# A change to a kernel

A Trainium2 kernel in raw Bass. Each change is traced through the code before it is run; then its result is given, and at the end why.

## The inputs

The reference program's inputs, by name, type and shape:

~~~text
x: float32 [8, 256, 64, 64]
L0_conv_w_qkv: float32 [768, 256, 1, 1]
L0_conv_w_dw: float32 [768, 1, 5, 5]
L0_conv_w_pw: float32 [768, 8, 1, 1]
L0_conv_w_proj: float32 [256, 512, 1, 1]
L1_conv_qkv_w: float32 [768, 256]
L1_conv_out_w: float32 [256, 256]
L1_conv_proj_lw: float32 [64, 64]
L1_conv_proj_lb: float32 [64]
~~~

## The kernel

This version passes the check below. Parts that the changes do not touch are left out, as marked.

~~~python
from contextlib import ExitStack
import concourse.bass as bass
from concourse import mybir
F32 = mybir.dt.float32
I32 = mybir.dt.int32
U32 = mybir.dt.uint32
ALU = mybir.AluOpType
ACT = mybir.ActivationFunctionType
AX = mybir.AxisListType
P = 128
C, HH, WW = 256, 64, 64
L = HH * WW
KT = C // P
PL, R = 16, 16
PW = R + 1
PAD = PW * PW
CH = 512
NCH = L // CH
NH, D = 4, 64
NBLK = L // D
TOPK = 6
D1 = D + 1
KVW = D + D1
NP = NBLK // 2
# ... lines 25 to 32 left out
D_ITEMS = KT * NCH
# ... lines 34 to 38 left out
TP = 16
# ... lines 40 to 49 left out
class Order:
    def __init__(self, eng, sem, base, total):
        self.eng, self.sem, self.base, self.total, self.n = eng, sem, base, total, 0
    def after(self, ins):
        self.n += 1
        ins.then_inc(self.sem, 1)
        self.eng.wait_ge(self.sem, self.base + self.n)
    def close(self):
        assert self.n == self.total, (self.n, self.total)
def build(nc, x, w0, taps, wp, w1, wo, lw, lb, consts, out, n_batch):
    with ExitStack() as ctx:
        def sb(name, shape, dt=F32):
            return ctx.enter_context(nc.sbuf_tensor(name, shape, dt))
        def sem(name):
            return ctx.enter_context(nc.semaphore(name))
        W0 = sb("W0", [P, KT, 3 * C])
        WP = sb("WP", [P, 4, C])
        W1 = sb("W1", [P, KT, NH, 3 * D])
        WO = sb("WO", [P, NH, C])
# ... lines 69 to 78 left out
        PS = ctx.enter_context(nc.psum_tensor("PS", [P, 8, CH], F32))
        kv_rows = nc.dram_tensor("kv_rows", (NBLK, D, D1), F32).ap()
# ... lines 81 to 83 left out
            def take(self, n):
                self.at += n
                assert self.at <= self.size, (self.at, self.size)
                return self.t[:, self.at - n:self.at]
# ... lines 88 to 105 left out
        NM = heads.take(2)
        DNQ = heads.take(6)
        RNQ = heads.take(6)
        MX8 = heads.take(8 * NH)
        l0 = Region(arena, ARENA)
        RAW = [l0.take(PL * PAD) for _ in range(3)]
        AGG = [l0.take(L), l0.take(L), RAW[1][:, 0:L]]
        IN = [l0.take(2 * PAD) for _ in range(3)]
        OUTG = [l0.take(2 * 256) for _ in range(3)]
        TW = [l0.take(2 * CH) for _ in range(2)]
        DW = [l0.take(8 * TAPS) for _ in range(2)]
        KTS = [l0.take(2 * P) for _ in range(2)]
        VTS = [l0.take(2 * (P + 1)) for _ in range(2)]
        WN, WD = [l0.take(P) for _ in range(2)], [l0.take(P) for _ in range(2)]
        DN = [l0.take(CH) for _ in range(2)]
        ADD0 = [AGG[1][:, k * CH:(k + 1) * CH] for k in range(2)]
# ... lines 122 to 127 stand in the diff
        KVD = FOLD[D:P, :].rearrange("p (m e) -> p m e", m=NBLK)
        KVQ = KVD
        ONA = l1.take(NP * P)
        SEL = ONA[0:D, 0:NH * NBLK]
        ROW = l1.take(2 * 8 * NBLK)
        QU = ROW[D:P, :]
        IDXR = ROW[0:1, :].bitcast(I32)
        gathered = l1.take(GD * 6 * KVW)
# ... lines 136 to 142 stand in the diff
        PT = [l1.take(TOPK * D) for _ in range(2)]
        XBM = PR[0][:, 0:KT * NBLK].rearrange("p (k n) -> p k n", k=KT)
        QB, KB, SC = PT[0][:, 0:4 * NBLK], PT[1][:, 0:4 * NBLK], PR[1][:, 0:4 * NBLK]
        COMP = l1.take(NH * NBLK)[0:D, :]
        IUF = l1.take(8 * NH)
        IDXF = l1.take(8 * NH)[0:D, :]
        IDX = l1.take(8 * NH)[0:D, :].bitcast(I32)
        IU = IUF[0:D, :].bitcast(U32)
        def chunk_of(tile, c):
            f = 2 * c
            oy, ox = f // 8, (f % 4) // 2
            return tile.rearrange("p (f r c) -> p f r c", f=PL, r=PW)[:, f:f + 2, oy:oy + R, ox:ox + R]
        def head_rows(tile, a):
            first = 32 * (a // 4) + a % 4
            return tile[first:first + 29:4, :]
        def raw_half(j, h):
# ... lines 159 to 173 left out
        s_st = [[sem(f"x_stored{kt}_{q}") for q in range(4)] for kt in range(KT)]
# ... lines 175 to 188 left out
        s_kv = sem("kv_summed")
        s_w2 = sem("kv_weights")
        s_qr = sem("q_relu")
        s_xp = sem("x_added_by_pool")
        s_xbm = sem("block_sums")
        s_qkb = sem("block_qk")
        s_qkc = sem("block_qk_copied")
        s_sc = sem("block_scores")
        s_idx = sem("block_indices")
        s_ir = [sem(f"indices_in_row{i}") for i in range(2)]
        s_zero1 = sem("zeros_set_layer1")
        s_qp = sem("qkv_tokens")
        s_sub = sem("max_subtracted")
        s_raw = sem("qkv_copied")
        s_exp = sem("features_exp")
        s_rc = sem("feature_sums")
# ... lines 205 to 213 stand in the diff
        s_cmp = sem("complement_stored")
        s_qu = [sem(f"q_in_upper_half{i}") for i in range(2)]
        s_gp = sem("gathered_by_pool")
        s_ga = sem("gathered_by_act")
        s_gd = sem("gathered_by_dve")
        s_s = sem("scores")
        s_nm = sem("scores_max")
        s_p = sem("scores_exp")
        s_t = sem("probs_turned")
        s_pt = sem("probs_stored")
        s_o = sem("attended")
        s_on = sem("normalised")
        s_cq = sem("kv_of_queries")
        s_kqa = sem("kv_of_queries_by_act")
        s_kqd = sem("kv_of_queries_by_dve")
        s_kvo = [sem(f"kv_written{i}") for i in range(2)]
# ... lines 230 to 244 left out
        LAST = (NBLK - 1) * KVW
        def settle(eng):
            eng.sem_inc(s_settled, 1)
        @block.sync
        def _(sp):
# ... lines 250 to 259 left out
            with sp.Fori(0, n_batch // 2) as pair:
                for half in range(2):
# ... lines 262 to 268 left out
                    def load_pair(n):
# ... lines 270 to 274 left out
                        if pr == 0:
                            settle(sp)
# ... lines 277 to 281 left out
                    def store_pair(n):
                        j, pr = n % 24 // 8, n % 8
                        i = conv_item(n)
                        if n == 24:
                            sp.wait_ge(s_xp, b * XADDS + 8)
                            settle(sp)
# ... lines 288 to 301 left out
                    for h in range(NH):
                        hd, hl = b * NH + h, h % 2
                        def q_to_upper(q):
                            if q < 2:
                                sp.wait_ge(s_tbe, hd * TP + 2 * q + 2)
                            else:
                                sp.wait_ge(s_s, hd * NP + 4 * (q - 1))
                            sp.dma_start(QU[:, q % 2 * CH:(q % 2 + 1) * CH], QO[hl][0:D, q * CH:(q + 1) * CH]
                                         ).then_inc(s_qu[q % 2], 16)
                        def kv_out(j):
                            sp.wait_ge(s_kvd, hd * 8 + j + 1)
                            sp.dma_start(kv_rows[8 * j:8 * j + 8].rearrange("m d e -> d m e"),
                                         KVD[:, 8 * j:8 * j + 8, :]).then_inc(s_kvo[j % 2], 16)
                        def kv_in(j):
                            sp.wait_ge(s_kvo[j % 2], hd * 64 + 16 * (j // 2 + 1))
                            sp.dma_start(FOLD[8 * j:8 * j + 8, :],
                                         kv_rows[8 * j:8 * j + 8].rearrange("m d e -> m (d e)")).then_inc(s_rel[j], 16)
                        if h >= 2:
# ... lines 320 to 345 stand in the diff
                            q_to_upper(q)
                    sp.wait_ge(s_tbe, (b + 1) * NH * TP)
                    settle(sp)
                    nxt = sp.snap((b + 1) % n_batch, min_val=0, max_val=n_batch - 1)
                    for kt in range(KT):
                        sp.dma_start(XN[:, kt, :], x[bass.ds(nxt, 1), kt].rearrange("o p n -> (o p) n")
                                     ).then_inc(s_ld, 16)
                    for kt in range(KT):
                        for q in range(4):
                            sp.wait_ge(s_xp, b * XADDS + 24 + 4 * kt + q + 1)
                            settle(sp)
                            sp.wait_ge(s_free[1], b * IT + 2 + count(ITEMS - D_ITEMS + 8 * kt + 2 * q + 1, 1))
                            cols = slice(q * L // 4, (q + 1) * L // 4)
                            sp.dma_start(out[bass.ds(b, 1), kt, :, cols].rearrange("o p n -> (o p) n"),
                                         X[:, kt, cols]).then_inc(s_st[kt][q], 16)
            for kt in range(KT):
# ... lines 362 to 365 left out
        def _(pool):
# ... lines 367 to 376 left out
            with pool.Fori(0, n_batch // 2) as pair:
                for half in range(2):
# ... lines 379 to 402 left out
                    for g in range(2):
                        for m in range(24):
                            toeplitz(24 * g + m)
                            if m == 9:
                                for k in range(3):
                                    pool.wait_ge(s_in[k], b * 512 + 32 * ((24 * g + 7 - k) // 3 + 1))
                                settle(pool)
                            if m >= 9 and m % 2:
                                chunk = chunk_of(RAW[0], (m - 9) // 2)
                                pool.tensor_scalar(chunk, chunk, 0.0, None, ALU.max).then_inc(s_qr, 1)
                        if g == 0:
                            wait_filled(pool, b, I_SUM1 + SUM_ITEMS[1] - 1)
                            settle(pool)
                            clear_halo(1)
                        for c in range(NCH):
                            add_to_x(8 * g + c, g * HALF_ITEMS + proj_item(c), planes(ADD0[c % 2]), x_planes(X, 0, c))
                    wait_filled(pool, b, L0_ITEMS - 1)
                    settle(pool)
                    pool.memset(kvb[:, :, 2 * D:KVW], 1.0)
                    pool.memset(SG[0][:, 0:1], 0.0).then_inc(s_zero1, 1)
# ... lines 423 to 444 stand in the diff
                                pool.load(pool_regs, pair_offsets(hl, p)[:, :, 0:3])
                                if p >= GD:
                                    pool.wait_ge(s_o, hd * NP + (p - GD + 1))
                                    settle(pool)
                                for j in range(6):
                                    off = pool.snap(pool_regs[j], min_val=0, max_val=LAST)
                                    last = pool.tensor_copy(G[p % GD][0:D, j // 3, j % 3, :],
                                                            KVB[0:D, bass.ds(off, KVW)])
                                last.then_inc(s_gp, 1)
                        for k in range(8):
                            i = 2 * k
                            add_to_x(16 + 8 * hp + k, L0_ITEMS + D_ITEMS * hp + i, ADD1[k % 2],
                                     X[:, i // 8, (i % 8) * CH:(i % 8 + 1) * CH])
                    wait_filled(pool, b, ITEMS - 1)
                    settle(pool)
        @block.tensor
        def _(pe):
            pe.wait_ge(s_w, 16 * 7)
            for h in range(NH):
# ... lines 464 to 466 left out
            for ot in range(KT):
                for h in range(NH):
                    last = nc.tensor.matmul(PS[:, 2 + ot, 0:1], lhsT=WO[0:D, h, ot * P:(ot + 1) * P],
                                            rhs=LB[0:D, :], start=(h == 0), stop=(h == NH - 1))
# ... lines 471 to 478 left out
            with pe.Fori(0, n_batch // 2) as pair:
                for half in range(2):
# ... lines 481 to 488 left out
                    for g in range(2):
# ... lines 490 to 543 left out
                        for j in range(3):
                            for c in range(NCH):
# ... lines 546 to 561 left out
                        attend_raw(NCH - 1)
# ... lines 563 to 565 left out
                        for c in range(NCH + 2):
                            if c < NCH:
# ... lines 568 to 582 left out
                    for h in range(NH):
                        for kt in range(KT):
                            last = nc.tensor.matmul(PS[:, 5, h * NBLK:(h + 1) * NBLK], lhsT=W1[:, kt, h, 0:2 * D],
                                                    rhs=XBM[:, kt, :], start=(kt == 0), stop=(kt == KT - 1))
                    last.then_inc(s_qkb, 1)
                    pe.wait_ge(s_qkc, b + 1)
                    settle(pe)
                    for h in range(NH):
                        cols = slice(h * NBLK, (h + 1) * NBLK)
                        last = nc.tensor.matmul(PS[0:D, 7, cols], lhsT=QB[0:D, cols], rhs=KB[0:D, cols],
                                                start=True, stop=True)
                    last.then_inc(s_sc, 1)
                    pe.wait_ge(s_zero1, b + 1)
                    for hp in range(2):
                        wait_emptied(pe, b, L0_ITEMS + D_ITEMS * hp - 1)
                        settle(pe)
                        for h in (2 * hp, 2 * hp + 1):
                            hd, hl = b * NH + h, h % 2
                            def turn(p):
# ... lines 602 to 608 stand in the diff
                                    pe.wait_ge(s_kvd, hd * 8 + p // 2 - 1)
# ... lines 610 to 628 stand in the diff
                                if p >= 2:
                                    pe.wait_ge(s_raw, hd * TP + p - 1)
                                for u in range(2):
                                    t = 2 * p + u
                                    for kt in range(KT):
                                        last = nc.tensor.matmul(
                                            PS[:, p % 2, u * 3 * D:(u + 1) * 3 * D], lhsT=XN[:, kt, t * P:(t + 1) * P],
                                            rhs=W1[:, kt, h, :], start=(kt == 0), stop=(kt == KT - 1))
                                last.then_inc(s_qp, 1)
                                if p >= 2:
                                    turn(p - 2)
                            turn(TP - 2)
                            turn(TP - 1)
                            pe.wait_ge(s_raw, (hd + 1) * TP)
                            pe.wait_ge(s_tbe, (hd + 1) * TP)
                            pe.wait_ge(s_kvd, (hd + 1) * 8)
                            settle(pe)
# ... lines 646 to 650 left out
                            def scores(p):
# ... lines 652 to 660 left out
                                settle(pe)
                                lower = QO[hl][0:D, p * P:(p + 1) * P]
                                upper = QU[:, p % 8 * P:(p % 8 + 1) * P]
                                for blk, side in ((0, 0), (1, 1), (1, 0), (0, 1)):
                                    rows = slice(D * side, D * (side + 1))
                                    cols = slice(D * blk, D * (blk + 1))
                                    last = nc.tensor.matmul(
                                        PS[D * blk:D * (blk + 1), 2 * (p % 2) + side, 0:3 * D],
                                        lhsT=(lower, upper)[side][:, cols], rhs=G[p % GD][rows, blk, :, 0:D],
# ... lines 670 to 687 left out
                            def complement(r, at, bank):
                                for k in range(8):
                                    for side in range(2):
                                        e = 16 * r + 8 * side + k
                                        if e < D1:
                                            last = nc.tensor.matmul(
                                                PS[D * side:D * (side + 1), bank, (at + k) * NBLK:(at + k + 1) * NBLK],
# ... lines 695 to 697 left out
                            def complements():
# ... lines 699 to 701 left out
                                settle(pe)
# ... lines 703 to 706 left out
                                settle(pe)
# ... lines 708 to 710 left out
                            def apply(p):
# ... lines 712 to 718 left out
                                at = p % 3 * 2 * D1
                                for i in range(3):
                                    for blk in range(2):
                                        nc.tensor.matmul(
                                            PS[D * blk:D * (blk + 1), 6 + t % 2, at:at + D1],
                                            lhsT=PT[p % 2][:, i * P + D * blk:i * P + D * (blk + 1)],
                                            rhs=G[p % GD][:, blk, i, D:KVW], start=(i == 0), stop=(i == 2))
                                for blk in range(2):
                                    n = 2 * p + blk
                                    last = nc.tensor.matmul(
                                        PS[D * blk:D * (blk + 1), 6 + t % 2, at + D1:at + 2 * D1],
                                        lhsT=QO[hl][D:P, n * D:(n + 1) * D], rhs=KVQ[:, n, :],
                                        start=True, stop=True)
                                last.then_inc(s_o, 1)
# ... lines 733 to 748 left out
                        pe.wait_ge(s_one, (b * NH + 2 * hp + 2) * NP)
                        for ot in range(KT):
                            for c in range(NCH):
                                i = L0_ITEMS + D_ITEMS * hp + NCH * ot + c
# ... lines 753 to 758 left out
                                if hp == 1 and NCH * ot + c in (9, 11):
                                    group_sum(b + 1, 0, (9, 11).index(NCH * ot + c))
        def empty_half(eng, e, b, g, copy, relu, weights, attend, project):
# ... lines 762 to 772 left out
            def turned(t, i):
                if i % 2 == e:
                    wait_filled(eng, b, i)
                    relu(KTS[t % 2], PS[:, i % 4, 0:2 * P])
                    copy(VTS[t % 2].rearrange("p (u n) -> p u n", u=2)[:, :, 0:P],
                         PS[:, i % 4, 2 * P:4 * P].rearrange("p (u n) -> p u n", u=2)).then_inc(s_free[e], 1)
            eng.wait_ge(s_zero, b * 6 + 5 + g)
            for j in range(3):
                for c in range(NCH):
                    i = base + I_QKV + 8 * j + c
                    if i % 2 == e:
                        wait_filled(eng, b, i)
                        copy(chunk_of(RAW[j], c), planes(PS[:, i % 4, :])).then_inc(s_free[e], 1)
# ... lines 786 to 789 left out
            conv(range(8, 24), copy)
            attend(0, NCH - 1)
# ... lines 792 to 794 left out
            for c in range(NCH + 2):
                if c < NCH:
# ... lines 797 to 799 left out
        def x_chunk(X, i):
            return X[:, i // NCH, (i % NCH) * CH:(i % NCH + 1) * CH]
        def norm_chunk(X, XN, layer, kt, q):
# ... lines 803 to 805 left out
            cols = slice(q * L // 4, (q + 1) * L // 4)
            return XN[:, kt, cols], X[:, kt, cols]
        @block.scalar
        def _(act):
            def copy(o, i):
                return nc.scalar.activation(o, i, ACT.Copy)
# ... lines 812 to 814 left out
            for h in range(NH):
                last = copy(WO[D:P, h, :], PS[D:P, h // 2, (h % 2) * C:(h % 2 + 1) * C])
# ... lines 817 to 823 left out
            with act.Fori(0, n_batch // 2) as pair:
                for half in range(2):
# ... lines 826 to 841 left out
                    for g in range(2):
# ... lines 843 to 853 left out
                        empty_half(act, 0, b, g, copy, relu, lambda src: None, denominators, project)
                    root(b, 1)
                    scale(1)
                    act.wait_ge(s_qkb, b + 1)
                    copy(QB[0:D, :], PS[0:D, 5, 0:4 * NBLK])
                    copy(KB[0:D, :], PS[D:P, 5, 0:4 * NBLK]).then_inc(s_qkc, 1)
                    act.wait_ge(s_zero1, b + 1)
                    for hp in range(2):
                        act.wait_ge(s_xp, b * XADDS + 16 + 8 * hp)
                        settle(act)
                        for h in (2 * hp, 2 * hp + 1):
                            hd, hl = b * NH + h, h % 2
                            def store_turned(p):
                                act.wait_ge(s_tb, hd * TP + p + 1)
                                copy(kvb[0:D, 4 * p:4 * p + 4, 0:D],
                                     PS[0:D, 2 + p % 2, 2 * P:4 * P].rearrange("p (m n) -> p m n", m=4))
                                nc.scalar.activation(QO[hl][:, p * 2 * P:(p + 1) * 2 * P], PS[:, 2 + p % 2, 0:2 * P],
# ... lines 871 to 883 stand in the diff
                                feat = sg[:, :, 1:4:2, :]
                                nc.scalar.activation(feat, feat, ACT.Exp).then_inc(s_exp, 1)
                            for p in range(TP - 3, TP):
                                store_turned(p)
                            def load_offsets(p):
                                act.load(act_regs, pair_offsets(hl, p)[:, :, 3:4])
                            def gather(p):
                                if p >= GD:
                                    act.wait_ge(s_o, hd * NP + (p - GD + 1))
                                for blk in range(2):
                                    off = act.snap(act_regs[blk], min_val=0, max_val=LAST)
                                    last = copy(G[p % GD][D:P, blk, 0, :], KVB[D:P, bass.ds(off, KVW)])
                                last.then_inc(s_ga, 1)
                            def exp(p):
                                act.wait_ge(s_nm, hd * NP + p + 1)
                                if p >= 2:
                                    act.wait_ge(s_t, hd * NP + p - 1)
                                nc.scalar.activation(
                                    PR[p % 2].rearrange("p (i s c) -> p s i c", i=3, s=2),
                                    PS[:, 2 * (p % 2):2 * (p % 2) + 2, 0:3 * D].rearrange("p s (i c) -> p s i c", i=3),
                                    ACT.Exp, bias=NM[:, p % 2:p % 2 + 1]).then_inc(s_p, 1)
                            def store_probs(p):
                                act.wait_ge(s_t, hd * NP + p + 1)
                                if p >= 2:
                                    act.wait_ge(s_o, hd * NP + p - 1)
                                copy(PT[p % 2], PS[:, 4 + p % 2, 0:TOPK * D]).then_inc(s_pt, 1)
                            def store_out(p):
                                x = p - TURN_LAG
                                copy(QO[hl][:, x * P:(x + 1) * P], PS[:, 4 + p % 2, 3 * P:4 * P]).then_inc(s_one, 1)
                            def store_complements():
                                for r in range(4):
# ... lines 915 to 924 stand in the diff
                                load_offsets(p)
                                gather(p)
                            for p in range(NP + 1):
                                if p == 1:
                                    store_complements()
                                if p >= 1:
                                    store_probs(p - 1)
                                if p + LEAD < NP:
                                    load_offsets(p + LEAD)
                                if p < NP:
                                    exp(p)
                                if p > TURN_LAG:
                                    store_out(p - 1)
                                if p + LEAD < NP:
                                    gather(p + LEAD)
                            act.wait_ge(s_ot, hd * 2 + 1)
                            left = NP - TURN_LAG
                            copy(QO[hl][:, left * P:(left + 4) * P], PS[:, 4, :]).then_inc(s_one, 4)
                            act.wait_ge(s_ot, hd * 2 + 2)
                            copy(QO[hl][:, (left + 4) * P:], PS[:, 5, 0:(TURN_LAG - 4) * P]).then_inc(s_one, TURN_LAG - 4)
                        for k in range(8):
                            chunk_for_pool(16 + 8 * hp + k, L0_ITEMS + D_ITEMS * hp + 2 * k, ADD1[k % 2],
                                           BIAS[:, k // 4:k // 4 + 1] if hp else 0.0)
                            if hp == 1 and k == 6:
                                root(b + 1, 0)
        @block.vector
        def _(dve):
            def copy(o, i):
                return nc.vector.tensor_copy(o, i)
            def relu(o, i):
                return nc.vector.tensor_scalar(o, i, 0.0, None, ALU.max)
            dve.wait_ge(s_wo, 2)
            nc.vector.tensor_copy(BIAS, PS[:, 2:4, 0]).then_inc(s_bias, 1)
# ... lines 958 to 964 stand in the diff
                return nc.vector.bn_stats(STATS[:, n // 8, n % 8, :], buf[:, n // 8, n % 8 * CH:(n % 8 + 1) * CH])
            def channel_moments(order, last):
                order.after(last)
                settle(dve)
                nc.vector.bn_aggr(mv[:, 0, :], STATS[:, 0])
                nc.vector.bn_aggr(mv[:, 1, :], STATS[:, 1]).then_inc(s_mv, 1)
            def deviations(order, bn, layer):
                dve.wait_ge(s_gm, bn * 4 + 2 * layer + 1)
                order.after(nc.vector.tensor_scalar(GM, PS[:, 6, 0:2 * KT], 1.0 / 8, None, ALU.mult))
                order.after(nc.vector.tensor_tensor(DEV, mv[:, :, 0], gm[:, :, 0], ALU.subtract))
                nc.vector.tensor_tensor(SQ, DEV, DEV, ALU.mult).then_inc(s_mv, 1)
            def variances(order, bn, layer):
                dve.wait_ge(s_gm, bn * 4 + 2 * layer + 2)
                order.after(nc.vector.scalar_tensor_tensor(out=VAR, in0=PS[:, 6, 8:8 + KT], scalar=1.0 / 8,
                                                           in1=gm[:, :, 1], op0=ALU.mult, op1=ALU.add))
                nc.vector.tensor_scalar(VAR, VAR, GN_EPS, None, ALU.add).then_inc(s_var, 1)
            def roots_inverse(order, bn, layer):
                dve.wait_ge(s_std, bn * 2 + layer + 1)
                order.after(nc.vector.reciprocal(RSTD, STD))
                order.after(nc.vector.tensor_tensor(NBIAS, gm[:, :, 0], RSTD, ALU.mult))
                nc.vector.tensor_scalar(NBIAS, NBIAS, -1.0, None, ALU.mult).then_inc(s_rstd, 1)
            first = Order(dve, s_dve, 0, MOMENTS)
# ... lines 987 to 994 left out
            with dve.Fori(0, n_batch // 2) as pair:
                for half in range(2):
                    b = dve.snap(2 * pair + half)
                    X, XN = BUF[half], BUF[1 - half]
                    order = Order(dve, s_dve, b * DVE_N + MOMENTS, DVE_N)
# ... lines 1000 to 1013 left out
                    for g in range(2):
                        def kv_weights(src):
                            dve.wait_ge(s_kv, b * 4 + 2 * g + src + 1)
                            order.after(nc.vector.tensor_copy(KSUM[:, src:src + 1], PS[:, 4 + src, P:P + 1]))
# ... lines 1018 to 1020 left out
                        def divide(src, c):
                            i = g * HALF_ITEMS + att_item(src, c)
                            dve.wait_ge(s_free[0], b * IT + 2 + count(i, 0))
                            order.after(nc.vector.reciprocal(DN[c % 2], DN[c % 2]))
                            wait_filled(dve, b, i + 1)
                            ps = PS[:, (i + 1) % 4, :]
                            if src == 0:
                                nc.vector.tensor_tensor(chunk_of(RAW[0], c), planes(ps), planes(DN[c % 2]),
                                                        ALU.mult).then_inc(s_free[1], 1)
                            else:
                                nc.vector.tensor_tensor(AGG[0][:, c * CH:(c + 1) * CH], ps, DN[c % 2],
# ... lines 1032 to 1041 left out
                        empty_half(dve, 1, b, g, copy, relu, kv_weights, divide, project)
                    plane_stats(1, NCH - 1)
                    for c in range(NCH - 3, NCH):
                        last = plane_stats(0, c)
                    channel_moments(order, last)
                    deviations(order, b, 1)
                    variances(order, b, 1)
                    roots_inverse(order, b, 1)
                    scale(1)
                    dve.wait_ge(s_xnd, b * 8 + 8)
                    nc.vector.tensor_reduce(XBM[:, 0, :], XN[:, 0, :].rearrange("p (m t) -> p m t", m=NBLK), AX.X,
                                            ALU.add)
                    dve.wait_ge(s_xna, b * 8 + 8)
                    nc.vector.tensor_reduce(XBM[:, 1, :], XN[:, 1, :].rearrange("p (m t) -> p m t", m=NBLK), AX.X,
                                            ALU.add).then_inc(s_xbm, 1)
                    dve.wait_ge(s_sc, b + 1)
                    order.after(copy(SC[0:D, :], PS[0:D, 7, 0:4 * NBLK]))
                    settle(dve)
                    for h in range(NH):
                        last = nc.vector.max(MX8[0:D, 8 * h:8 * h + 8], SC[0:D, h * NBLK:(h + 1) * NBLK])
                    order.after(last)
                    settle(dve)
                    for h in range(NH):
# ... lines 1065 to 1072 stand in the diff
                            if k == 0:
                                last = nc.vector.tensor_scalar(picked, IOTA, at, None, ALU.is_equal)
                            else:
                                last = nc.vector.scalar_tensor_tensor(out=picked, in0=IOTA, scalar=at, in1=picked,
                                                                      op0=ALU.is_equal, op1=ALU.add)
                        order.after(last)
                    for hp in range(2):
                        for h in (2 * hp, 2 * hp + 1):
                            hd, hl = b * NH + h, h % 2
                            torder = Order(dve, s_dveb, hd * 2 * TP, 2 * TP)
                            def sums(p):
                                dve.wait_ge(s_exp, hd * TP + p + 1)
                                feat = SG[p % 3].rearrange("p (u s d) -> p u s d", u=2, s=4)[:, :, 1:4:2, :]
                                part = slice(4 * (p % 3), 4 * (p % 3) + 4)
                                su = SU[:, part].rearrange("p (u s) -> p u s", u=2)
                                torder.after(nc.vector.tensor_reduce(su, feat, AX.X, ALU.add))
                                nc.vector.reciprocal(RC[:, part], SU[:, part]).then_inc(s_rc, 1)
                            def store_kv(q):
                                dve.wait_ge(s_tb, hd * TP + 2 * q + 2)
                                at = 6 - 2 * (q % 2)
                                blocks = KVD.rearrange("p (q j r) e -> p q j r e", j=4, r=2)[:, q]
                                for odd in range(2):
                                    last = copy(blocks[:, :, odd, :],
                                                PS[D:P, at + odd, 0:4 * D1].rearrange("p (j e) -> p j e", j=4))
                                last.then_inc(s_kvd, 1)
                            for p in range(TP):
                                if p >= 1:
                                    sums(p - 1)
                                dve.wait_ge(s_raw, hd * TP + p + 1)
# ... lines 1102 to 1104 left out
                                torder.after(nc.vector.tensor_reduce(mx, qk, AX.X, ALU.max))
# ... lines 1106 to 1109 left out
                            sums(TP - 1)
# ... lines 1111 to 1113 left out
                            if h == 0:
                                dve.wait_ge(s_selt, b + 1)
                                for k in range(NH):
# ... lines 1117 to 1123 left out
                            def gather(p):
                                if p >= GD:
                                    dve.wait_ge(s_o, hd * NP + (p - GD + 1))
                                for j in range(4):
                                    off = dve.snap(dve_regs[j], min_val=0, max_val=LAST)
                                    last = copy(G[p % GD][D:P, j // 2, 1 + j % 2, :], KVB[D:P, bass.ds(off, KVW)])
# ... lines 1130 to 1136 left out
                            def normalise(t):
                                n = min(3, NP - 3 * t)
                                o = PS[:, 6 + t % 2, 0:2 * n * D1].rearrange("p (j s c) -> p j s c", j=n, s=2)
                                dn = DNQ[:, 0:2 * n].rearrange("p (j s) -> p j s", j=n)
                                rn = RNQ[:, 0:2 * n].rearrange("p (j s) -> p j s", j=n)
                                dve.wait_ge(s_o, hd * NP + 3 * t + n)
                                vorder.after(nc.vector.tensor_tensor(dn.unsqueeze(3), o[:, :, :, D:D1], EPSV.unsqueeze(
                                    1).unsqueeze(3).broadcast_to([P, n, 2, 1]), ALU.add))
                                vorder.after(nc.vector.reciprocal(RNQ[:, 0:2 * n], DNQ[:, 0:2 * n]))
                                on = ONA[:, 3 * t * P:(3 * t + n) * P].rearrange("p (j s c) -> p j s c", j=n, s=2)
                                nc.vector.tensor_tensor(on, o[:, :, :, 0:D], rn.unsqueeze(3).broadcast_to([P, n, 2, D]),
                                                        ALU.mult).then_inc(s_on, 1)
                            def store_complements():
                                for r in range(5):
                                    dve.wait_ge(s_cq, hd * 5 + r + 1)
                                    if r < 4:
                                        last = copy(KVQ[:, :, 16 * r + 8:16 * r + 16],
                                                    PS[D:P, 4 + r, :].rearrange("p (e n) -> p n e", e=8))
# ... lines 1155 to 1164 stand in the diff
                                load_offsets(p)
                                gather(p)
                            for p in range(NP):
                                if p + LEAD < NP:
                                    load_offsets(p + LEAD)
                                maxima(p)
                                if p == 1:
                                    store_complements()
                                if p + LEAD < NP:
                                    gather(p + LEAD)
                                if p >= 5 and p % 3 == 2:
                                    normalise((p - 5) // 3)
                            for t in range((NP - 1 - 5) // 3 + 1, TRIOS):
                                normalise(t)
                            vorder.close()
                        for k in range(8):
# ... lines 1181 to 1183 left out
                            if hp == 0:
                                ins = nc.vector.tensor_tensor(xc, PS[:, i % 4, :], xc, ALU.add)
                            else:
                                ins = nc.vector.scalar_tensor_tensor(out=xc, in0=PS[:, i % 4, :],
                                                                     scalar=BIAS[:, i // NCH:i // NCH + 1], in1=xc,
# ... lines 1189 to 1195 left out
                            if hp == 1 and k == 3:
                                channel_moments(order, last)
                            elif hp == 1 and k == 4:
                                deviations(order, b + 1, 0)
                            elif hp == 1 and k == 5:
                                variances(order, b + 1, 0)
                            elif hp == 1 and k == 6:
                                roots_inverse(order, b + 1, 0)
                    order.close()
def kernel(**inputs):
# ... lines 1206 to 1229 left out
    w = np.asarray(inputs["L1_conv_qkv_w"]).reshape(3, NH, D, C)
    a["w1"] = w.transpose(3, 1, 0, 2).reshape(KT, P, NH, 3 * D).transpose(1, 0, 2, 3)
    a["wo"] = np.asarray(inputs["L1_conv_out_w"]).T.reshape(NH, D, C).transpose(1, 0, 2)
# ... lines 1233 to 1251 left out
~~~

## The check

Each version is built for the chip and then run in the instruction-level simulator with its race detector on. The run must end, and the outputs must be finite and agree with the reference within bounds. A version can fail by a data race, a semaphore race, a deadlock, NaN or inf, wrong values, a read of memory that it has not written, or a refusal by the build. The simulator fills memory that was never written with NaN and refuses most reads of bytes that still belong to an earlier tile. The race detector takes semaphore waits and drains, with what follows from them, as order. Queue order serves between TensorE's matmuls and transposes, except in the row-tile case below; on another engine it does not order a compute instruction's write after an earlier compute instruction's read, whatever the distance. It also counts as data races, when nothing orders them, two engines on one PSUM bank and 32-partition quadrant, reads included; two matmuls from different row tiles of one tiling mode into one bank and quadrant; and two Pool instructions in which different Q7 cores both read or both write the same 16 partitions, the cores being counted from each operand's start partition. A wait on an engine's compute instruction covers its earlier compute instructions. Most reads of SBUF or PSUM bytes last written under another tensor's name are refused, padding included.

## Change 1, to the kernel above

~~~diff
--- before.py
+++ after.py
@@ -122,6 +122,7 @@
         l1 = Region(arena, ARENA)
         KVB = l1.take(NBLK * KVW)
         kvb = KVB.rearrange("p (m n) -> p m n", m=NBLK)
+        twos = KVB.rearrange("p (t w n) -> p t w n", w=2, n=KVW)
         QO = [l1.take(L) for _ in range(2)]
         FOLD = l1.take(NBLK * D1)
         KVM = FOLD[0:D, :].rearrange("p (d e) -> p d e", d=D)
@@ -136,7 +137,6 @@
         G = [gathered[:, k * 6 * KVW:(k + 1) * 6 * KVW].rearrange("p (b i n) -> p b i n", b=2, i=3)
              for k in range(GD)]
         tokens = Region(gathered, GD * 6 * KVW)
-        VN = [tokens.take(8 * D1) for _ in range(2)]
         SG = [tokens.take(8 * D) for _ in range(3)]
         ADD1 = SG
         PR = [l1.take(TOPK * D) for _ in range(2)]
@@ -205,9 +205,8 @@
         s_nrm = sem("features_normalised")
         s_tb = sem("qk_turned")
         s_tbe = sem("qk_stored")
-        s_vd = [sem(f"v_spread{i}") for i in range(2)]
-        s_ones = sem("ones_set")
-        s_kd = [sem(f"k_in_upper_half{i}") for i in range(2)]
+        s_v2 = sem("v_in_both_halves")
+        s_kv2 = sem("kv_in_both_halves")
         s_kvd = sem("kv_of_blocks_stored")
         s_rel = [sem(f"kv_turned{i}") for i in range(8)]
         s_selt = sem("selection_turned")
@@ -320,26 +319,13 @@
                             sp.wait_ge(s_o, hd * NP - NP)
                         sp.dma_start(IDXR[:, hl * 8 * NBLK:(hl + 1) * 8 * NBLK].rearrange("o (n k) -> o n k", k=8),
                                      IDX[:, 8 * h:8 * h + 8]).then_inc(s_ir[hl], 16)
-                        def k_to_upper(j):
-                            sp.wait_ge(s_tbe, hd * TP + 2 * j + 2)
-                            sp.dma_start(kvb[D:P, 8 * j:8 * j + 8, 0:D],
-                                         kvb[0:D, 8 * j:8 * j + 8, 0:D]).then_inc(s_kd[j % 2], 16)
-                        for gr in range(4):
-                            sp.wait_ge(s_raw, hd * TP + 4 * (gr + 1))
-                            v = VN[gr % 2].rearrange("p (t n) -> p t n", t=8)[:, :, 0:D]
-                            blocks = kvb.rearrange("p (t u) n -> p t u n", u=2)[:, 8 * gr:8 * gr + 8]
-                            for u in range(2):
-                                for side in range(2):
-                                    sp.dma_start(blocks[D * side:D * (side + 1), :, u, D:2 * D],
-                                                 v[D * u:D * (u + 1)]).then_inc(s_vd[gr % 2], 16)
-                            for j in range(max(0, 2 * gr - 2), 2 * gr if gr < 3 else 8):
-                                if j >= 2:
-                                    kv_in(j - 2)
-                                k_to_upper(j)
-                                if j == 7:
-                                    q_to_upper(0)
-                                    q_to_upper(1)
-                                kv_out(j)
+                        for j in range(8):
+                            if j >= 2:
+                                kv_in(j - 2)
+                            if j == 3:
+                                q_to_upper(0)
+                                q_to_upper(1)
+                            kv_out(j)
                         kv_in(6)
                         kv_in(7)
                         for q in range(2, QUADS):
@@ -423,22 +409,36 @@
                     for hp in range(2):
                         for h in (2 * hp, 2 * hp + 1):
                             hd, hl = b * NH + h, h % 2
-                            if h:
-                                pool.wait_ge(s_o, hd * NP)
+                            def k_to_upper(p):
+                                pool.wait_ge(s_tbe, hd * TP + p + 1)
                                 settle(pool)
-                            for s in range(2):
-                                last = pool.memset(VN[s].rearrange("p (t n) -> p t n", t=8)[:, :, D:D1], 1.0)
-                            last.then_inc(s_ones, 1)
+                                for w in range(2):
+                                    last = pool.tensor_copy(twos[D:P, 2 * p:2 * p + 2, 1 - w, 0:D],
+                                                            twos[0:D, 2 * p:2 * p + 2, w, 0:D])
+                                last.then_inc(s_kv2, 1)
                             for p in range(TP):
                                 sg = SG[p % 3].rearrange("p (u s d) -> p u s d", u=2, s=4)
                                 feat = sg[:, :, 1:4:2, :]
                                 rc = RC[:, 4 * (p % 3):4 * (p % 3) + 4].rearrange("p (u s) -> p u s", u=2)
                                 pool.wait_ge(s_rc, hd * TP + p + 1)
+                                if p >= 1:
+                                    pool.wait_ge(s_v2, 2 * (hd * TP + p))
+                                if p >= 4:
+                                    pool.wait_ge(s_kv2, hd * TP + p - 3)
+                                settle(pool)
                                 pool.tensor_tensor(feat, feat, rc.unsqueeze(3).broadcast_to([P, 2, 2, D]),
                                                    ALU.mult).then_inc(s_nrm, 1)
-                            pool.wait_ge(s_tbe, (hd + 1) * TP)
-                            for k in range(2):
-                                pool.wait_ge(s_vd[k], (hd + 1) * 128)
+                                pool.wait_ge(s_nrm, hd * TP + p + 1)
+                                settle(pool)
+                                for side in range(2):
+                                    here, there = slice(D * side, D * (side + 1)), slice(D - D * side, P - D * side)
+                                    pool.tensor_copy(twos[there, 2 * p:2 * p + 2, 1, D:2 * D],
+                                                     twos[here, 2 * p:2 * p + 2, 0, D:2 * D]).then_inc(s_v2, 1)
+                                if p >= 3:
+                                    k_to_upper(p - 3)
+                            for p in range(TP - 3, TP):
+                                k_to_upper(p)
+                            pool.wait_ge(s_kv2, (hd + 1) * TP)
                             pool.wait_ge(s_ir[hl], (b * 2 + hp + 1) * 16)
                             settle(pool)
                             for p in range(NP):
@@ -602,7 +602,6 @@
                                 pe.wait_ge(s_nrm, hd * TP + p + 1)
                                 if p == 0:
                                     pe.wait_ge(s_idx, b + 1)
-                                    pe.wait_ge(s_ones, hd + 1)
                                 if p >= 2:
                                     pe.wait_ge(s_tbe, hd * TP + p - 1)
                                 if p % 2 == 0 and p >= 4:
@@ -610,19 +609,18 @@
                                 if p == 2 and hl == 1:
                                     pe.wait_ge(s_one, hd * NP)
                                 sg = SG[p % 3]
-                                vn = VN[p // 4 % 2]
                                 for u in range(2):
                                     for s in range(2):
                                         nc.tensor.transpose(PS[:, 2 + p % 2, (2 * s + u) * P:(2 * s + u + 1) * P],
                                                             sg[:, (4 * u + 2 * s) * D:(4 * u + 2 * s + 2) * D], ident)
                                 at = 6 - 2 * (p // 2 % 2)
                                 for u in range(2):
-                                    t, j = 2 * (p % 4) + u, 2 * (p % 2) + u
+                                    j = 2 * (p % 2) + u
                                     for odd in range(2):
                                         rows = slice(D * odd, D * (odd + 1))
                                         last = nc.tensor.matmul(PS[D:P, at + odd, j * D1:(j + 1) * D1],
                                                                 lhsT=sg[rows, (4 * u + 3) * D:(4 * u + 4) * D],
-                                                                rhs=vn[rows, t * D1:(t + 1) * D1],
+                                                                rhs=twos[rows, 2 * p + u, 0, D:KVW],
                                                                 start=True, stop=True)
                                 last.then_inc(s_tb, 1)
                             for p in range(TP):
@@ -871,13 +869,10 @@
                                                      ACT.Copy, scale=QSC).then_inc(s_tbe, 1)
                             for p in range(TP):
                                 act.wait_ge(s_qp, hd * TP + p + 1)
-                                if p % 4 == 0 and p >= 8:
-                                    act.wait_ge(s_vd[p // 4 % 2], hd * 128 + 64 * (p // 8))
                                 sg = SG[p % 3].rearrange("p (u s d) -> p u s d", u=2, s=4)
                                 ps = PS[:, p % 2, 0:6 * D].rearrange("p (u s d) -> p u s d", u=2, s=3)
-                                vn = VN[p // 4 % 2].rearrange("p (t n) -> p t n", t=8)
                                 copy(sg[:, :, 0:4:2, :], ps[:, :, 0:2, :])
-                                copy(vn[:, 2 * (p % 4):2 * (p % 4) + 2, 0:D], ps[:, :, 2, :]).then_inc(s_raw, 1)
+                                copy(twos[:, 2 * p:2 * p + 2, 0, D:2 * D], ps[:, :, 2, :]).then_inc(s_raw, 1)
                                 if p >= 3:
                                     store_turned(p - 3)
                                 act.wait_ge(s_sub, hd * TP + p + 1)
@@ -915,10 +910,7 @@
                                     act.wait_ge(s_cq, hd * 5 + r + 1)
                                     copy(KVQ[:, :, 16 * r:16 * r + 8],
                                          PS[0:D, 4 + r, :].rearrange("p (e n) -> p n e", e=8)).then_inc(s_kqa, 1)
-                            act.wait_ge(s_tbe, (hd + 1) * TP)
-                            for k in range(2):
-                                act.wait_ge(s_vd[k], (hd + 1) * 128)
-                                act.wait_ge(s_kd[k], (hd + 1) * 64)
+                            act.wait_ge(s_kv2, (hd + 1) * TP)
                             act.wait_ge(s_ir[hl], (b * 2 + hp + 1) * 16)
                             settle(act)
                             for p in range(LEAD):
@@ -958,7 +950,7 @@
             dve.sem_inc(s_free[1], 2)
             dve_regs = [dve.alloc_register(f"offset{k}") for k in range(4)]
             MOMENTS = 6
-            DVE_N = 2 * MOMENTS + 4 + 4 * NCH + 3 + 7
+            DVE_N = 2 * MOMENTS + 4 + 4 * NCH + 3 + 8
             mv = MV.rearrange("p (k s) -> p k s", k=KT)
             gm = GM.rearrange("p (k s) -> p k s", k=KT)
             def chunk_stats(buf, n):
@@ -1065,8 +1057,10 @@
                         last = nc.vector.max_index(IU[:, 8 * h:8 * h + 8], MX8[0:D, 8 * h:8 * h + 8],
                                                    SC[0:D, h * NBLK:(h + 1) * NBLK])
                     order.after(last)
+                    upper = lambda tile: tile.rearrange("p (h k) -> p h k", h=NH)[:, :, 3:6]
+                    order.after(copy(IDXF, IU))
+                    order.after(nc.vector.tensor_scalar(upper(IU), upper(IU), 1, None, ALU.bitwise_xor))
                     nc.vector.tensor_scalar(IDX, IU, float(KVW), None, ALU.mult).then_inc(s_idx, 1)
-                    order.after(copy(IDXF, IU))
                     for k in range(TOPK):
                         for h in range(NH):
                             picked, at = SEL[:, h * NBLK:(h + 1) * NBLK], IDXF[:, 8 * h + k:8 * h + k + 1]
@@ -1155,10 +1149,7 @@
                                     else:
                                         last = copy(KVQ[:, :, D:D1], PS[0:D, 6, 0:NBLK].unsqueeze(2))
                                     last.then_inc(s_kqd, 1)
-                            dve.wait_ge(s_tbe, (hd + 1) * TP)
-                            for k in range(2):
-                                dve.wait_ge(s_vd[k], (hd + 1) * 128)
-                                dve.wait_ge(s_kd[k], (hd + 1) * 64)
+                            dve.wait_ge(s_kv2, (hd + 1) * TP)
                             dve.wait_ge(s_ir[hl], (b * 2 + hp + 1) * 16)
                             settle(dve)
                             for p in range(LEAD):
~~~

### Trace

1. The hunks, in order.
- Arena: `twos`, a view of `KVB` as [P, 32, 2, 129]. `VN` goes, so `SG` starts at offset 0 of `gathered`.
- Semaphores: `s_vd`, `s_ones`, `s_kd` go; `s_v2`, `s_kv2` come.
- SP: the V and K spreading DMAs go; `q_to_upper(0)` and `q_to_upper(1)` move to j == 3.
- Pool: the ones memset and the `s_o` wait go; V and K copies across halves come, with own-engine waits.
- PE: the `s_ones` wait goes; the KV matmul reads `twos`.
- ACT: V is copied into `twos[..., 0, D:2*D]`, and the `s_vd` wait goes. The gather wait becomes `s_kv2`.
- DVE: `DVE_N` ends in 8; `IDXF` is copied earlier; an XOR on `IU` columns 3:6; the gather wait becomes `s_kv2`.

2. Layout. Token tile t holds block 2t on partitions 0-63 and 2t+1 on 64-127. ACT stores V at w=0, so the lower half has block 2t in its own place, and the upper half has 2t+1 in the place of 2t. Pool side 0 copies lower w=0 to upper w=1, putting block 2t in place 2t+1. Side 1 copies upper w=0 to lower w=1, putting 2t+1 in its own place. The upper half is thus pairwise swapped. For K, `twos[D:P, ..., 1 - w, 0:D]` from `twos[0:D, ..., w, 0:D]` swaps in the same way. At p=15 the slice is 30:32 of 32, in range.

3. Do the offsets match the swap? ACT loads `[:, :, 3:4]` for upper place 0 and DVE fills upper places 1 and 2, so upper indices are 3 to 5. `upper(IU)` covers `3:6` and XORs by 1, so n^1 times 129 lands where block n stands. Pool reads `0:3` unchanged from the lower half. The largest value remains 63, within `LAST`. The DVE offset load is left out; its four copies to `1 + j % 2` fit indices 4 and 5.

4. Does `SEL` see swapped numbers? `order.after(copy(IDXF, IU))` precedes the XOR and waits, so `IDXF` holds the true indices and the write after read on `IU` is ordered. The IDX product follows the XOR's own `order.after`. Counting: score copy, max, max_index make 3; IDXF, XOR and six picks make 8. This matches `3 + 8`.

5. Is the XOR legal? Both operands are uint32 SBUF views on DVE. The Trainium skill's page on DVE scalar operands and raw-bit mode says XOR is exact on the 32-bit lane and an immediate is a raw pattern. The code passes integer 1, not a float; how the builder encodes it is not printed. No fault is visible, but some risk remains.

6. The KV matmul. `rhs=twos[rows, 2 * p + u, 0, D:KVW]` is 65 columns: V and the ones column. Rows `D * odd` hold block 2t+odd, matching `lhsT=sg[rows, ...]`. The ones come from `pool.memset(kvb[:, :, 2 * D:KVW], 1.0)` over all partitions before `s_zero1`, which PE waits for. No later copy reaches column 2D. V is ordered by ACT's copy, then its exp with `s_exp`, DVE's `s_rc`, Pool's `s_nrm`, and PE's wait on `s_nrm`. The read is of written, ordered data.

7. Are Pool's copies ordered among the Q7 cores? Counted from operand starts, side 0 has cores 0-3 reading 0-63 and writing 64-127; side 1 has them reading 64-127 and writing 0-63. Their reads are disjoint, as are their writes, and side 0 reads w=0 while side 1 writes w=1. `k_to_upper` reads 0-63 and writes 64-127 with the same cores as side 0.
The 128-partition multiply uses cores 4-7 on 64-127, so it needs waits on both sides. After it comes `pool.wait_ge(s_nrm, hd * TP + p + 1)`. Before it, at p=1, `s_v2` must be 2·(hd·16+1), both copies of trip 0. At p=4, `s_kv2` must be hd·16+1, after `k_to_upper(0)` in trip 3. At p=15 it is hd·16+12, after `k_to_upper(11)` in trip 14. After the three tail calls Pool waits for `(hd + 1) * TP`, which also covers the last V copies. Gathers use cores 0-3 on 0-63, aligned with every neighbour. `add_to_x` follows that wait too.

8. Can these waits lock? Pool in trip p waits for `s_tbe` at hd·16+p-2, given by ACT `store_turned(p - 3)`. ACT issues that in its trip p before exp(p), and `s_rc` for p already needs exp(p). The increment is therefore already on its way. For the tail, PE `turn(14)` and `turn(15)` need `s_nrm` 15 and 16, given within Pool's loop. ACT and DVE wait for `s_kv2` only after their token work; Pool needs nothing later from them. No cycle appears.

9. Does head h+1 overwrite V or K still being gathered? ACT's first V copy waits for `s_qp`, from a PE matmul behind the earlier head's scores and applies. Those consume G, filled by all three engines; the exact gather waits in `scores` are left out. Pool's copies come later through `s_rc`. Overwriting therefore follows PE's consumption.

10. `SG` now lies on bytes 0 to 6143 of `gathered`, over other parts of `G`. ACT's write follows `s_qp`, hence all earlier applies, so the dropped `s_o` wait on Pool is not needed. In the other direction, gathers into G wait for `s_kv2`, which follows all `s_tbe` and so every PE read of `SG`. The region shrinks from 2576 to 1536 elements. Slot reuse at p follows `turn(p - 3)`, issued ahead of QKV matmul p.

11. Do the replaced waits lose anything? `s_kv2` at (hd+1)·16 follows every `s_tbe` and every earlier Pool V copy, so ACT and DVE gather complete data. Pool's lower K is covered by its own `s_tbe` waits.

12. SP. `q_to_upper(1)` waits for `s_tbe` hd·16+4: queries 512-1023 are `store_turned` 2 and 3. Its `QU` slots were last read by the preceding head's scores, ahead of the turns that lead to this `s_tbe`. `kv_out` still waits for `s_kvd`, and `kv_in(6)`, `kv_in(7)` remain. Where SP waits for `s_idx` is left out; the diff does not move the index DMA.

13. Weighing. The riskiest new access is Pool's 64-partition copies beside the 128-partition multiply, closed by the `s_nrm`, `s_v2` and `s_kv2` waits with exact counts. The XOR's immediate is a lesser doubt. No fault was found; the forecast is a pass.

Verdict before the run: it passes the check (chance of passing: 86 in 100).

### Result

The version passed the check. It also gave the right result on a Trainium2 chip.

## Why change 1 passed

A near version failed with a data race:

~~~text
RaceCondition: Serialization hazard (Pool instruction with Q7 core 4 writing SBUF partitions 64-79 then Pool instruction with Q7 core 0 writing SBUF partitions 64-79): the earlier instruction is Pool instruction #162 and engine Pool is only synchronized with Pool instructions through #161 when the current instruction issues; two Q7 cores both reading, or both writing, the same 16 SBUF partitions at the same time can corrupt data and hang the Pool engine (seen on trn2 hardware). Make the Pool engine wait for the earlier instruction's completion before it issues the current one.
Earlier instruction:
[cut]
~~~

From that version to this one:

~~~diff
--- before.py
+++ after.py
@@ -206,4 +206,5 @@
         s_tb = sem("qk_turned")
         s_tbe = sem("qk_stored")
+        s_v2 = sem("v_in_both_halves")
         s_kv2 = sem("kv_in_both_halves")
         s_kvd = sem("kv_of_blocks_stored")
@@ -421,10 +422,17 @@
                                 rc = RC[:, 4 * (p % 3):4 * (p % 3) + 4].rearrange("p (u s) -> p u s", u=2)
                                 pool.wait_ge(s_rc, hd * TP + p + 1)
+                                if p >= 1:
+                                    pool.wait_ge(s_v2, 2 * (hd * TP + p))
+                                if p >= 4:
+                                    pool.wait_ge(s_kv2, hd * TP + p - 3)
+                                settle(pool)
                                 pool.tensor_tensor(feat, feat, rc.unsqueeze(3).broadcast_to([P, 2, 2, D]),
                                                    ALU.mult).then_inc(s_nrm, 1)
+                                pool.wait_ge(s_nrm, hd * TP + p + 1)
+                                settle(pool)
                                 for side in range(2):
                                     here, there = slice(D * side, D * (side + 1)), slice(D - D * side, P - D * side)
                                     pool.tensor_copy(twos[there, 2 * p:2 * p + 2, 1, D:2 * D],
-                                                     twos[here, 2 * p:2 * p + 2, 0, D:2 * D])
+                                                     twos[here, 2 * p:2 * p + 2, 0, D:2 * D]).then_inc(s_v2, 1)
                                 if p >= 3:
                                     k_to_upper(p - 3)
~~~

The deciding rule is in the check and the near version's message: two Pool instructions may not have different Q7 cores write, or read, the same 16 partitions unless Pool waits for the earlier one. Cores count from each operand's start partition.

The multiply on `feat` starts at partition 0, so core 4 writes partitions 64-79. The V copy with side 0 writes `twos[there, ...]` with `there` starting at 64, so core 0 writes 64-79. Different columns do not help.

The near version had no wait between these two. Its message names that order, core 4 then core 0, and says Pool was synchronised only through #161 while the earlier instruction was #162. It does not print the lines; the multiply followed by the side 0 copy is the likely pair.

Here `pool.wait_ge(s_nrm, hd * TP + p + 1)` after the multiply closes that pair. The reverse pair, copies and then the next multiply, is closed by `s_v2` at 2·(hd·16+p) from p = 1 and by `s_kv2` at hd·16+p-3 from p = 4. The tail copies are closed by `pool.wait_ge(s_kv2, (hd + 1) * TP)`. The near version also lacked the waits for the reverse pair, but its run stopped before testing them alone: not run.

The trace in hindsight. The forecast was right. Step 7 decided it: it counted cores from the operand starts and placed a wait on each side of the multiply. Its counts hold: `s_v2` 2·(hd·16+1) at p = 1, `s_kv2` hd·16+1 at p = 4 and hd·16+12 at p = 15.

Step 8 is false as worded: "Pool needs nothing later from them". Pool's gathers from p = GD wait on `s_o`, which needs the ACT and DVE work of that head. It is true only up to the last `s_kv2` increment, so the conclusion on locking stands.

The pass settles step 5's doubt about the XOR immediate; the chip result was right too. Steps 3, 9 and 12 leaned on left-out lines (DVE's offset load, waits in `scores`, SP's `s_idx` wait) and said so.

To carry over. When half-partition Pool copies are put beside a full 128-partition Pool instruction, count the Q7 cores from each operand's start partition and check for a Pool wait in both directions, including the loop's next trip and its tail.
